# A change to a kernel

A Trainium2 kernel in raw Bass. Each change is traced through the code before it is run; then its result is given, and at the end why.

## The inputs

The reference program's inputs, by name, type and shape:

~~~text
x: float32 [8, 256, 512]
ctx_2048: float32 [8, 256, 512]
L0_attn_Wq: float32 [512, 2048]
L0_attn_Wk: float32 [512, 512]
L0_attn_Wv: float32 [512, 512]
L0_attn_Wo: float32 [2048, 512]
L0_attn_bo: float32 [512]
L0_xattn_ssm_kernel: float32 [32, 512]
L0_xattn_D: float32 [32]
L0_ffn_w_gate_up: float32 [4096, 512]
L0_ffn_w_proj: float32 [512, 2048]
~~~

## The kernel

This version passes the check below. Parts that the changes do not touch are left out, as marked.

~~~python
import itertools
from contextlib import ExitStack
import concourse.bass as bass
import numpy as np
from concourse import mybir
F32 = mybir.dt.float32
F16 = mybir.dt.float16
BF16 = mybir.dt.bfloat16
I32 = mybir.dt.int32
ALU = mybir.AluOpType
ACT = mybir.ActivationFunctionType
AX_X = mybir.AxisListType.X
AX_XY = mybir.AxisListType.XY
ABSMAX = bass.bass_isa.ReduceOp.absmax
P = 128
B, S, D = 8, 256, 512
TT = S // P
DB = D // P
NH, NG, DH = 32, 8, 64
# ... lines 20 to 22 left out
K_UNITS = KV // (2 * P)
UNITS = K_UNITS + NG
LATE = 3
EARLY = UNITS - LATE
CB = NH * DH // P
CAUSAL = S + P
HM, HD = 32, 8
ND = HD // 2
NP = HD * ND + HD // 2
WRAP = HD + ND - 1
LB = D // P
HID = 4 * D
HB = HID // P
GROUP = 64
AHEAD = 4
WQT = (2 * HID * D + D * HID) // (P * 512) // B
# ... lines 39 to 47 left out
RING = 3
# ... lines 49 to 53 left out
def decoder_layer(nc, x, ctx_pairs, wq, wk, wv, wo, bo, kern, dcoef, w_gu, w_p, rope_cos, rope_sin, key_bias, query_bias,
# ... lines 55 to 67 left out
    with ExitStack() as stack:
        def sem(name):
            return stack.enter_context(nc.semaphore(name))
        def sb_in(where):
            return lambda name, shape, dt=F32: where.enter_context(nc.sbuf_tensor(name, shape, dt))
        sb = sb_in(stack)
        bank = stack.enter_context(nc.psum_tensor("bank", [P, 8, 512], F32))
# ... lines 75 to 80 stand in the diff
        with ExitStack() as p1:
            sb1 = sb_in(p1)
            w_hi = sb1("w_hi", [P, DB, NH * DH + 2 * KV], F16)
# ... lines 84 to 86 left out
            xin = sb1("xin", [P, TT, D])
            parts = sb1("parts", [P, RING, 2, 2, S])
            halves = sb1("halves", [P, 2, 2, 2, S], F16)
            ctx_hi = sb1("ctx_hi", [P, CB, S], F16)
            ctx_lo = sb1("ctx_lo", [P, CB, S], F16)
            xres = sb1("xres", [P, TT, D])
# ... lines 93 to 116 left out
            gsum = sb1("gsum", [P, WQT, 512 // GROUP])
            gscale = sb1("gscale", [P, WQT, 512 // GROUP], BF16)
            gthr = sb1("gthr", [P, WQT, 512 // GROUP])
            w_bf = sb1("w_bf", [P, WQT, 512], BF16)
            wffn = sb1("wffn", [P, WQT, 512])
        with ExitStack() as p2:
# ... lines 123 to 130 stand in the diff
            cpair = sb2("cpair", [P, AHEAD, LB * B, WRAP])
            toep = sb2("toep", [P, AHEAD, D])
            outT = sb2("outT", [P, LB, B, HM, HD])
# ... lines 134 to 160 left out
        sc = region_c[:].rearrange("p (n c) -> p n c", n=3)
        sc_first = sc[:, :, 0:REP * S].rearrange("p n (h s) -> p n h s", h=REP)
        sc_second = sc[:, :, REP * S:].rearrange("p n (h s) -> p n h s", h=REP)
        bias_rows = slice(2 * HALF, 3 * HALF)
        key_bias_s = xres[:, 0, 0:S // 2].bitcast(F16)
        kpad = w_bf[0:HM].rearrange("p t n -> p (t n)").bitcast(F32)[:, 0:P + D]
# ... lines 167 to 172 stand in the diff
        k_cols, v_cols = slice(NH * DH, NH * DH + KV), slice(NH * DH + KV, NH * DH + 2 * KV)
        W_PIECES = {
            I_K: [(wk_raw, w_hi[:, :, k_cols], w_lo[:, :, k_cols])],
            I_V: [(wv_raw, w_hi[:, :, v_cols], w_lo[:, :, v_cols])],
            I_Q: [(wq_raw[:, :, c], w_hi[:, :, c], w_lo[:, :, c]) for c in q_cols],
            I_O: [(wo_raw[:, c % 2], wo_hi[:, rows, :], wo_lo[:, rows, :]) for c, rows in enumerate(o_rows)],
# ... lines 179 to 201 left out
        ln_step = sem("ln_step")
# ... lines 203 to 212 left out
        unit_hi_done = sem("unit_hi_done")
        unit_lo_done = sem("unit_lo_done")
        unit_stored = [sem(f"unit_stored{n}") for n in range(2)]
        unit_in = [sem(f"unit_in{n}") for n in range(UNITS)]
# ... lines 217 to 230 left out
        ctx_lo_done = sem("ctx_lo_done")
        pv_free = sem("pv_free")
# ... lines 233 to 238 stand in the diff
        spread_done = sem("spread_done")
        quant_stored = sem("quant_stored")
        x2r_in = sem("x2r_in")
# ... lines 242 to 278 left out
        STEPS = NG + 2
# ... lines 280 to 284 left out
        QUANT_STEPS = 11
        THRESHOLDS, DIGITS = 4, 8
        TURN = 512
# ... lines 288 to 296 left out
        def wait_apart(eng, signal, value):
            eng.wait_ge(signal, value)
            eng.sem_inc(passed, 1)
        block = stack.enter_context(nc.Block())
        @block.sync
        def _(sp):
            def load_x(b):
                sp.dma_start(xin[:], x_t[b]).then_inc(xin_in, 16)
            def load_residual(b):
                sp.dma_start(xres[:], x_t[b]).then_inc(xres_in, 16)
            def load_ffn(b):
                sp.dma_start(wffn[:, 0:GUT, :], gu_t[b]).then_inc(wffn_in, 16)
                sp.dma_start(wffn[:, GUT:WQT, :].rearrange("p a (c d) -> p (a c) d", d=S), p_t[b]).then_inc(wffn_in, 16)
            def store_ffn(b):
                sp.wait_ge(quant_step, QUANT_STEPS * (b + 1))
                sp.dma_start(guq_t[b], w_ternary[:, 0:GUT, :]).then_inc(quant_stored, 16)
                for t in range(WQT - GUT):
                    sp.dma_start(pq_t[b, :, 2 * t:2 * t + 2, :],
                                 w_ternary[:, GUT + t, :].rearrange("p (c d) -> p c d", d=S)).then_inc(quant_stored, 16)
            def store_x2(b):
                sp.wait_ge(x2_ready, TT * (b + 1))
                sp.dma_start(x2_t[b], xres[:]).then_inc(x2_stored, 16)
            def load_piece(n, dst, src):
                sp.dma_start(dst, src).then_inc(w_in[n], 16)
# ... lines 321 to 340 left out
            def store_unit(b, n):
                sp.wait_ge(unit_lo_done, UNITS * b + n + 1)
                sp.dma_start(halves_d[n].rearrange("c r j s -> (r j) c s"),
                             halves[:, n % 2].rearrange("p v a s -> p (v a) s")).then_inc(unit_stored[n % 2], 16)
# ... lines 345 to 359 left out
            def place_early(b):
                store_unit(b, 0)
                for n in range(1, EARLY):
                    store_unit(b, n)
                    place_unit(b, n - 1)
                place_unit(b, EARLY - 1)
# ... lines 366 to 388 left out
            place_early(1)
            def load_head(h, p):
# ... lines 391 to 399 stand in the diff
                    store_unit(b, n)
                    place_unit(b, n)
            def next_share(b):
                store_ffn(b - 1)
# ... lines 404 to 427 stand in the diff
            sp.wait_ge(y_filled, 1)
            for h in range(2, AHEAD):
# ... lines 430 to 434 left out
            with sp.Fori(0, B) as b:
                sp.wait_ge(y_done, TT * (b + 1))
                sp.dma_start(out_t[b], x2r[:, bass.ds(TT * b, TT), :]).then_inc(out_stored, 16)
            sp.wait_ge(out_stored, 16 * B)
        @block.tensor
        def _(pe):
# ... lines 441 to 455 left out
            def project(b, n):
                if n == 0:
                    pe.wait_ge(hT_lo_done, TT * (b + 1))
                elif 3 <= n < EARLY:
                    pe.wait_ge(unit_turned, UNITS * b + n - 2)
                elif n >= EARLY + TT:
                    pe.wait_ge(unit_turned, UNITS * b + n - 1)
                elif n >= EARLY:
                    pe.wait_ge(v_ready, TT * b + n - EARLY + 1)
# ... lines 465 to 476 left out
            def scores(b, g):
# ... lines 478 to 480 left out
                if g:
                    pe.wait_ge(tanh_done, NG * b + g)
                else:
                    pe.wait_ge(unit_turned, UNITS * b + EARLY)
# ... lines 485 to 490 left out
                both(bank[:, SC_BANKS[2], :], 1, slice(REP * g, REP * (g + 1)), slice(P, S)).then_inc(sc_filled, 1)
            def values(b, g, first):
                pe.wait_ge(masked, NG * b + g + 1)
# ... lines 494 to 496 left out
                for o in range(2):
                    if 2 * g + o >= 3:
                        pe.wait_ge(pv_free, 2 * NG * b + 2 * g + o - 2)
                    elif g == o == 0 and not first:
                        pe.wait_ge(pv_free, 2 * NG * b)
                    dst = bank[:, pv_bank(g, o), :].rearrange("p (h s) -> p h s", h=2)
# ... lines 503 to 562 left out
            def convolve(h, n):
                p = n % 2
                pe.wait_ge(kv_ready, h + 1)
                for l in range(LB):
                    dst = bank[:, 4 * p + l, :].rearrange("p (b c) -> p b c", c=HD * HD)[:, :, 0:NP]
# ... lines 568 to 600 left out
            def up(b, p, n, guarded):
# ... lines 602 to 605 left out
                for half in range(2):
                    for t in range(2):
                        dst = bank[:, 2 * half + n % 2, t * S:(t + 1) * S]
# ... lines 609 to 657 left out
        def _(act):
# ... lines 659 to 662 left out
            def take_values(b, i):
                act.wait_ge(v_filled, TT * b + i + 1)
                act.activation(v1[:, i, :, 0:DH], bank[:, WO_BANKS[i], :].rearrange("p (g c) -> p g c", g=NG),
                               ACT.Copy, scale=V_DOWN).then_inc(v_ready, 1)
            def high_weight(n, c):
                raw, hi, _ = W_PIECES[n][c]
                act.wait_ge(wscale_step, 4 * (n + 1))
                if n == I_O:
# ... lines 671 to 673 left out
                    act.copy(hi, raw).then_inc(w_hi_done, 1)
                else:
                    act.activation(hi, raw, ACT.Copy, scale=wscale[:, n:n + 1]).then_inc(w_hi_done, 1)
            def take_sums(b, g, first):
                for o in range(2):
                    act.wait_ge(pv_filled, 2 * (NG * b + g) + o + 1)
                    if o == 0 and (g or not first):
                        act.wait_ge(rsum_turned, NG * b + g)
                    last = act.copy(rsum[o * DH:(o + 1) * DH], bank[DH:P, pv_bank(g, o), :])
                last.then_inc(sums_copied, 1)
            def high_ctx(b, g, first):
                act.wait_ge(pv_free, 2 * (NG * b + g) + 2)
# ... lines 686 to 688 left out
            def high_unit(b, n, first=False):
                act.wait_ge(unit_summed, UNITS * b + n + 1)
                if n >= 2 or not first:
                    act.wait_ge(unit_stored[n % 2], 16 * (STORES * b + n // 2))
                act.copy(halves[:, n % 2, 0], parts[:, n % RING, 0]).then_inc(unit_hi_done, 1)
# ... lines 694 to 711 stand in the diff
                        act.wait_ge(tanh_done, NG * b + step + 1)
                        act.activation(s, s, ACT.Exp, scale=CAP).then_inc(exp_done, 1)
# ... lines 714 to 719 stand in the diff
                        take_sums(b, step - 2, first)
                    if 2 < step < 2 + LATE:
# ... lines 722 to 740 stand in the diff
            high_weight(I_V, 0)
            for c in range(Q_PIECES):
                high_weight(I_Q, c)
                if c == 1:
                    for n in range(K_UNITS):
                        high_unit(0, n, first=True)
            for n in range(K_UNITS, EARLY):
                high_unit(0, n, first=True)
            act.wait_ge(fills, 4)
            act.wait_ge(w_lo_done, FIRST[I_O])
            attend(0, first=True)
# ... lines 752 to 762 stand in the diff
                    src = bank[:, 4 + i, :].rearrange("p (l h r) -> p l h r", l=LB, r=HD)
                    heads = slice(i % TT * (HM // TT), (i % TT + 1) * (HM // TT))
                    dst = qT[:, :, bass.ds(2 * pair + i // TT, 1), heads, :].rearrange("p l a h r -> p l (a h) r")
                    act.copy(dst[:, :, :, 0:HD], src)
                    act.copy(dst[:, :, :, HD:WRAP], src[:, :, :, 0:WRAP - HD]).then_inc(qT_free, 1)
            act.wait_ge(quant_stored, QUANT_STORES * B)
            for n in range(TURNS):
# ... lines 770 to 772 left out
                if n < GU_TURNS:
                    rows = slice(n * TURN, (n + 1) * TURN)
                    act.dma_start_transpose(guT[:, :, rows], guq_d[rows]).then_inc(tern_in, 16)
# ... lines 776 to 778 left out
            def stage_out(b):
                act.copy(stage.rearrange("p l (h r) -> p l h r", r=HD),
                         outT[:, :, bass.ds(b, 1), :, :].rearrange("p l a h r -> p l (a h) r")).then_inc(staged, 1)
# ... lines 782 to 792 left out
            def high_hidden(b, p, q):
                act.wait_ge(hn_done, 4 * b + q + 1)
                act.copy(hn_hi[:, 4 * q:4 * q + 4, :], hid[:, p, 4 * q:4 * q + 4, :]).then_inc(hn_hi_done, 1)
# ... lines 796 to 820 left out
            ffn(B - 1, 1, last=True)
            for q in range(4):
# ... lines 823 to 839 stand in the diff
            def low(b, i):
                dve.wait_ge(hT_hi_done, TT * b + i + 1)
                dve.scalar_tensor_tensor(hT_lo[:, :, i * P:(i + 1) * P], bank[:, i, :].rearrange("p (k s) -> p k s", k=DB),
                                         ACT_SCALE, hT_hi[:, :, i * P:(i + 1) * P], ALU.mult, ALU.subtract
                                         ).then_inc(hT_lo_done, 1)
            def rotate(b, n, first=False):
                src = bank[:, unit_bank(n), :].rearrange("p (a s) -> p a s", a=2)
                slot = parts[:, n % RING]
                dve.wait_ge(unit_filled, UNITS * b + n + 1)
                if n >= RING or not first:
                    dve.wait_ge(unit_lo_done, UNITS * b + n - RING + 1 if n >= RING else UNITS * b)
                dve.tensor_tensor(slot[:, 0], src, cos_s[:].unsqueeze(1).to_broadcast([P, 2, S]), ALU.mult)
                dve.tensor_tensor(slot[:, 1], src[:, ::-1, :], sin_s[:], ALU.mult).then_inc(unit_turned, 1)
            def normalise(b, g, first):
                n = NG * b + g + 1
                if g or not first:
                    dve.wait_ge(pv_free, 2 * (NG * b + g))
# ... lines 857 to 861 left out
                dve.transpose(rsumT[:], rinv[:].unsqueeze(2).to_broadcast([P, 2 * S // SQ, SQ])).then_inc(rsum_done, 1)
                dve.wait_ge(rsum_done, n)
                if g >= 2:
                    dve.wait_ge(ctx_lo_done, NG * b + g - 1)
                elif g == 0 and not first:
                    dve.wait_ge(x2_ready, TT * b)
                for o in range(2):
                    rows = slice(o * DH, (o + 1) * DH)
                    dve.tensor_tensor(ctx32[rows, g % 2].rearrange("p h s -> p (h s)"), bank[0:DH, pv_bank(g, o), :],
                                      rsumT[rows], ALU.mult).then_inc(pv_free, 1)
            def output(b, i, dst=None):
# ... lines 873 to 879 left out
                dve.tensor_tensor(xres[:, i, :] if dst is None else dst, xres[:, i, :], scratch, ALU.add).then_inc(x2_ready, 1)
# ... lines 881 to 895 left out
            def find_scale(n):
# ... lines 897 to 906 left out
                dve.tensor_scalar(wscale[:, one], winv[:, one], W_TOP, None, ALU.mult).then_inc(wscale_step, 1)
            def low_weight(n, c):
                raw, hi, lo = W_PIECES[n][c]
                dve.wait_ge(w_hi_done, FIRST[n] + c + 1)
                dve.scalar_tensor_tensor(lo, raw, wscale[:, n:n + 1], hi, ALU.mult, ALU.subtract).then_inc(w_lo_done, 1)
            def weigh_wo(step):
# ... lines 913 to 916 left out
                    largest_of_pieces(I_O)
                if step == WO_SCALED:
# ... lines 919 to 929 stand in the diff
                dve.tensor_reduce(gsum[:], w_bf[:].rearrange("p t (n c) -> p t n c", c=GROUP), AX_X, ALU.add,
                                  apply_absolute_value=True).then_inc(quant_step, 1)
                dve.wait_ge(quant_step, base + 1)
                dve.tensor_scalar(gscale[:], gsum[:], 1.0 / GROUP, 1e-8, ALU.mult, ALU.max).then_inc(quant_step, 1)
                dve.wait_ge(quant_step, base + 2)
                dve.tensor_scalar(gthr[:], gscale[:], 257.0 / 512.0, None, ALU.mult).then_inc(quant_step, 1)
# ... lines 936 to 1001 stand in the diff
            find_scale(I_K)
            low_weight(I_K, 0)
            for i in range(TT):
                low(0, i)
# ... lines 1006 to 1015 left out
            dve.tensor_scalar(cap_scale[:], wpow[:, I_K:I_K + 1], wpow[:, I_Q:I_Q + 1], by / (DH ** 0.5 * CAP),
                              ALU.mult, ALU.mult).then_inc(undo_done, 1)
            dve.tensor_scalar(dist_scale[:], winv[:, I_K:I_K + 1], winv[:, I_Q:I_Q + 1], 1.0 / (by * BIAS_SCALE), ALU.mult, ALU.mult
                              ).then_inc(undo_done, 1)
# ... lines 1020 to 1028 stand in the diff
                              dist_scale[bias_rows], None, ALU.mult).then_inc(bias_done, 1)
            dve.wait_ge(kern_in, 32)
            dve.tensor_tensor(kpad[:, P:P + 1], kpad[:, P:P + 1], dcol[:], ALU.add).then_inc(kpad_step, 1)
            attend(0, first=True)
# ... lines 1033 to 1050 stand in the diff
                if n >= 2 * TT:
                    dve.wait_ge(qT_free, n - 2 * TT + 1)
                dve.tensor_scalar(hbuf[:, n % (2 * TT), :], x2r[:, n, :], ln2_mv[:, n, 0:1], ln2_rstd[:, n:n + 1],
                                  ALU.subtract, ALU.mult).then_inc(h2_done, 1)
            dve.wait_ge(qT_free, TT * B)
            dve.sem_inc(mix_done, 1)
            def mix(h, p, first=False):
# ... lines 1058 to 1060 left out
                q = qT[:, :, :, bass.ds(h, 1), :].rearrange("p l b a r -> p (l b) (a r)")
# ... lines 1062 to 1089 left out
            def residual(b):
                for i in range(TT):
                    tok = x2r[:, bass.ds(TT * b + i, 1), :].rearrange("p a d -> p (a d)")
# ... lines 1093 to 1099 stand in the diff
                    standardise(hbuf[:, i, :], tok, i, B + 2 + b, h3_done)
            def low3(b, p):
                for i in range(TT):
                    dve.wait_ge(h3_hi_done, TT * b + i + 1)
                    dve.scalar_tensor_tensor(h3_lo[:, p, :, i * P:(i + 1) * P], bank[:, 6 + i, :].rearrange("p (k s) -> p k s", k=DB),
                                             ACT_SCALE, h3_hi[:, p, :, i * P:(i + 1) * P], ALU.mult, ALU.subtract
                                             ).then_inc(h3_lo_done, 1)
            def gated(b, p, n):
                dve.wait_ge(silu_done, HB // 2 * b + n + 1)
                dve.scalar_tensor_tensor(hid[:, p, 2 * n:2 * n + 2, :].rearrange("p a s -> p (a s)"), bank[:, 2 + n % 2, :],
                                         1.0 / ACT_SCALE, silu[:, n % 2], ALU.mult, ALU.mult).then_inc(hid_done, 1)
            def mean_square(b):
# ... lines 1112 to 1114 left out
                dve.tensor_scalar(mean[:], sumT[:].rearrange("p (n c) -> p n c", c=SQ)[:, :, 0], 1.0 / (HID * ACT_SCALE ** 2),
                                  RMS_EPS / ACT_SCALE ** 2, ALU.mult, ALU.add).then_inc(mean_done, 1)
            def spread_rms(b):
                wait_apart(dve, rms_done, b + 1)
                dve.transpose(rmsT[:], rms[:].unsqueeze(2).to_broadcast([P, S // SQ, SQ])).then_inc(rms_turned, 1)
            def scaled(b, p, q):
# ... lines 1121 to 1124 left out
                dve.tensor_tensor(h, h, rmsT[:].unsqueeze(1).to_broadcast([P, 4, S]), ALU.mult).then_inc(hn_done, 1)
            def low_hidden(b, p, q):
                dve.wait_ge(hn_hi_done, 4 * b + q + 1)
                rows = slice(4 * q, 4 * q + 4)
                dve.tensor_tensor(hn_lo[:, rows, :], hid[:, p, rows, :], hn_hi[:, rows, :], ALU.subtract).then_inc(hn_lo_done, 1)
            def finish(b):
                for i in range(TT):
                    tok = x2r[:, bass.ds(TT * b + i, 1), :].rearrange("p a d -> p (a d)")
                    dve.wait_ge(down_filled, TT * b + i + 1)
                    dve.scalar_tensor_tensor(tok, bank[:, 4 + i, :], 1.0 / ACT_SCALE, tok, ALU.mult, ALU.add).then_inc(y_done, 1)
# ... lines 1135 to 1176 left out
        def _(pool):
            def deviation(n, steps=None, mv=ln_mv, var=ln_var, rstd=ln_rstd, tiles=slice(0, TT)):
                wait_apart(pool, ln_step, 2 * TT * (n + 1) if steps is None else steps)
                v, r = var[:, tiles], rstd[:, tiles]
                pool.tensor_scalar(v, mv[:, tiles, 1], LN_EPS, None, ALU.add).then_inc(var_done, 1)
                pool.wait_ge(var_done, n + 1)
                pool.tensor_tensor(r, v, exponent[:].to_broadcast([P, tiles.stop - tiles.start]), ALU.pow).then_inc(rstd_done, 1)
            def deviation3(b):
                deviation(B + 2 + b, 2 * TT * (2 * B + b + 1))
            def add_parts(b, n):
# ... lines 1187 to 1196 stand in the diff
                    last = pool.affine_select(s, s, pattern=[[0, REP], [1, P]],
                                              compare_op=ALU.is_ge, fill=0.0, base=0, channel_multiplier=-1)
                last.then_inc(masked, 1)
            def low_ctx(b, g):
                pool.wait_ge(ctx_hi_done, NG * b + g + 1)
                pool.tensor_tensor(ctx_lo[:, 2 * g:2 * g + 2, :], ctx32[:, g % 2], ctx_hi[:, 2 * g:2 * g + 2, :],
                                   ALU.subtract).then_inc(ctx_lo_done, 1)
# ... lines 1204 to 1206 left out
            def attend(b, first=False, last=False):
                for step in range(STEPS):
                    if step >= 4:
                        low_ctx(b, step - 4)
                    if 2 <= step < 2 + LATE:
# ... lines 1212 to 1221 stand in the diff
                        for c in range(2 * (step - WO_SCALED - 1), 2 * (step - WO_SCALED)):
                            raw, hi, lo = W_PIECES[I_O][c]
                            pool.wait_ge(w_hi_done, FIRST[I_O] + c + 1)
                            pool.tensor_tensor(lo, raw, hi, ALU.subtract).then_inc(wo_lo_done, 1)
# ... lines 1226 to 1236 stand in the diff
            pool.memset(k_low[P - HALF:], 0.0).then_inc(fills, 1)
            pool.wait_ge(fills, 3)
            pool.memset(q_high[P - HALF:], 0.0).then_inc(fills, 1)
            pool.wait_ge(fills, 4)
# ... lines 1241 to 1251 stand in the diff
            attend(B - 1, last=True)
            def products(n):
                p = n % 2
                c = cpair[:, n]
                ahead = bass.AP(c.tensor, c.offset, [c.ap[0], [WRAP, LB * B], [1, ND], [1, HD]])
                here = c[:, :, 0:HD].unsqueeze(2).to_broadcast([P, LB * B, ND, HD])
                pool.tensor_tensor(kv[:, p, :, 0:ND * HD].rearrange("p c (n r) -> p c n r", r=HD), here, ahead, ALU.mult)
                pool.tensor_tensor(kv[:, p, :, ND * HD:NP], c[:, :, 0:ND], c[:, :, ND:HD], ALU.mult).then_inc(kv_ready, 1)
            def halve(h, p):
                pool.wait_ge(y_free, h + 1)
                slots = prod[:, p]
# ... lines 1263 to 1272 stand in the diff
                pool.wait_ge(toep_in[n], 32)
                pool.wait_ge(y_filled, n - 1)
# ... lines 1275 to 1284 left out
            def accumulate(b, p, n):
# ... lines 1286 to 1288 left out
                else:
                    pool.wait_ge(sqsum_done, HB // 2 * b + n)
                    pool.tensor_tensor(sqsum[:, p], sqsum[:, p], square[:, n % 2], ALU.add).then_inc(sqsum_done, 1)
            def inverse_rms(b):
                pool.wait_ge(mean_done, b + 1)
                pool.tensor_tensor(rms[:], mean[:], exponent[:].to_broadcast([P, S // SQ]), ALU.pow).then_inc(rms_done, 1)
# ... lines 1295 to 1310 left out
def shape_constants():
# ... lines 1312 to 1320 left out
    at = np.arange(S, dtype=np.float64) - S // 2
# ... lines 1322 to 1326 left out
    return cos, sin, key_bias, query_bias, np.eye(P, dtype=np.float32)
# ... lines 1328 to 1348 left out
~~~

## The check

Each version is built for the chip and then run in the instruction-level simulator with its race detector on. The run must end, and the outputs must be finite and agree with the reference within bounds. A version can fail by a data race, a semaphore race, a deadlock, NaN or inf, wrong values, a read of memory that it has not written, or a refusal by the build. The simulator fills memory that was never written with NaN and refuses most reads of bytes that still belong to an earlier tile.

## Change 1, to the kernel above

~~~diff
--- before.py
+++ after.py
@@ -75,6 +75,8 @@
         ident_s = sb("ident_s", [P, P])
         ln_stats = sb("ln_stats", [P, TT, 6])
         ln_mv = sb("ln_mv", [P, TT, 2])
+        ln2_mv = sb("ln2_mv", [P, B * TT, 2])
+        x2_mv = sb("x2_mv", [P, TT, 2])
         ln_var = sb("ln_var", [P, TT])
         ln_rstd = sb("ln_rstd", [P, TT])
         exponent = sb("exponent", [P, 1])
@@ -123,8 +125,6 @@
             sb2 = sb_in(p2)
             x2r = sb2("x2r", [P, B * TT, D])
             hbuf = sb2("hbuf", [P, 2 * TT, D])
-            ln2_stats = sb2("ln2_stats", [P, B * TT, 6])
-            ln2_mv = sb2("ln2_mv", [P, B * TT, 2])
             ln2_var = sb2("ln2_var", [P, B * TT])
             ln2_rstd = sb2("ln2_rstd", [P, B * TT])
             kv = sb2("kv", [P, 2, LB * B, NP])
@@ -167,6 +167,8 @@
         wffn_parts = wffn[:].rearrange("p t n -> p (t n)").bitcast(BF16).rearrange("p (v t n) -> p v t n", v=2, t=WQT)
         wo_raw = wffn[:, 0:4].rearrange("p (v c) n -> p v c n", v=2)
         w_by, w_ternary = wffn_parts[:, 0], wffn_parts[:, 1]
+        CUT_SLOT = 2
+        w_cut = sc[:, CUT_SLOT].bitcast(BF16).rearrange("p (t n) -> p t n", t=WQT)
         I_K, I_V, I_Q, I_O = range(4)
         q_cols = [slice(c * (NH * DH // Q_PIECES), (c + 1) * (NH * DH // Q_PIECES)) for c in range(Q_PIECES)]
         o_rows = [slice(c * (CB // O_PIECES), (c + 1) * (CB // O_PIECES)) for c in range(O_PIECES)]
@@ -233,6 +235,7 @@
         wo_filled = sem("wo_filled")
         wo_undone = sem("wo_undone")
         x2_ready = sem("x2_ready")
+        x2_mv_done = sem("x2_mv_done")
         x2_stored = sem("x2_stored")
         w_rounded = sem("w_rounded")
         quant_step = sem("quant_step")
@@ -391,9 +394,9 @@
                 src = bass.AP(kpad_d.tensor, h * (P + D) + 1, [[1, P], [1, D]])
                 sp.dma_start(toep[:, p, :], src).then_inc(toep_in[p], 16)
                 sp.dma_start(cpair[:, p], ctx_pairs[h]).then_inc(toep_in[p], 16)
-            def next_residual(b):
-                store_x2(b - 1)
+            def next_residual(b, seen):
                 sp.wait_ge(x2_stored, 16 * b)
+                sp.wait_ge(ln_step, seen)
                 load_residual(b)
             def late_units(b):
                 for n in range(EARLY, UNITS):
@@ -404,24 +407,27 @@
                 sp.wait_ge(quant_stored, QUANT_STORES * b)
                 load_ffn(b)
             with sp.Fori(1, B - 2) as b:
-                next_residual(b)
+                store_x2(b - 1)
+                next_share(b)
                 late_units(b)
-                next_share(b)
+                next_residual(b, 4 * TT * (b + 1))
                 sp.wait_ge(t_filled, TT * (b + 2))
                 load_x(b + 2)
                 place_early(b + 1)
-            next_residual(B - 2)
-            late_units(B - 2)
-            next_share(B - 2)
-            place_early(B - 1)
-            next_residual(B - 1)
-            late_units(B - 1)
+            for b in range(B - 2, B):
+                store_x2(b - 1)
+                next_share(b)
+                late_units(b)
+                if b < B - 1:
+                    next_residual(b, 4 * TT * (b + 1))
+                    place_early(b + 1)
+                else:
+                    next_residual(b, 4 * TT * b + 2 * TT)
             def load_x2(tiles):
                 rows = x2_d[tiles.start * P:tiles.stop * P]
                 sp.dma_start(x2r[:, tiles, :], rows.rearrange("(n p) d -> p n d", p=P)).then_inc(x2r_in, 16)
             sp.wait_ge(unit_filled, UNITS * B)
             load_x2(slice(0, (B - 1) * TT))
-            next_share(B - 1)
             for h in range(2):
                 load_head(h, h)
             store_ffn(B - 1)
@@ -694,18 +700,18 @@
             def round_share(f):
                 act.wait_ge(wffn_in, 32 * (f + 1))
                 act.copy(w_bf[:], wffn[:]).then_inc(w_rounded, 1)
-            def spread(f, what, step, part=None):
-                rows = slice(0, WQT) if part is None else slice(part * (WQT // 2), (part + 1) * (WQT // 2))
+            def spread(f, what, dst, step, part):
+                rows = slice(part * (WQT // 2), (part + 1) * (WQT // 2))
                 act.wait_ge(quant_step, QUANT_STEPS * f + step)
-                act.copy(w_by[:, rows].rearrange("p t (n c) -> p t n c", c=GROUP),
-                         what[:, rows].unsqueeze(3).to_broadcast([P, rows.stop - rows.start, 512 // GROUP, GROUP])
+                act.copy(dst[:, rows].rearrange("p t (n c) -> p t n c", c=GROUP),
+                         what[:, rows].unsqueeze(3).to_broadcast([P, WQT // 2, 512 // GROUP, GROUP])
                          ).then_inc(spread_done, 1)
             def attend(b, first=False, last=False):
                 for step in range(STEPS):
-                    if step < TT:
-                        take_values(b, step)
                     if step < NG:
                         s = sc[:, step % 3]
+                        if step == CUT_SLOT and not first:
+                            act.wait_ge(quant_step, QUANT_STEPS * (b - 1) + DIGITS)
                         act.wait_ge(sc_filled, NG * b + step + 1)
                         act.activation(s.rearrange("p (n c) -> p n c", n=3), bank[:, 0:3, :], ACT.Tanh, scale=cap_scale[:]
                                        ).then_inc(tanh_done, 1)
@@ -714,6 +720,8 @@
                     elif step == NG and not last:
                         for i in range(TT):
                             high(b + 1, i)
+                    if step < TT:
+                        take_values(b, step)
                     if step == 2:
                         high_unit(b, EARLY)
                     if step >= 2:
@@ -722,19 +730,33 @@
                         high_unit(b, EARLY + step - 2)
                     if step >= 3:
                         high_ctx(b, step - 3, first)
-                    if step in (0, 1) and not first:
-                        spread(b - 1, gthr, THRESHOLDS, step)
-                    if step in (5, 6) and not first:
-                        spread(b - 1, gscale, DIGITS, step - 5)
+                    if step == NG and not first and not last:
+                        round_share(b)
+                    if last and step == 5:
+                        round_share(b)
+                    if last and 6 <= step < 8:
+                        spread(b, gthr, w_by, THRESHOLDS, step - 6)
+                    if last and step >= 8:
+                        spread(b, gscale, w_by, DIGITS, step - 8)
                     if first and WO_SCALED < step <= WO_SCALED + O_PIECES // 2:
                         for c in range(2):
                             high_weight(I_O, 2 * (step - WO_SCALED - 1) + c)
                 high_ctx(b, NG - 1, first)
-                if not last:
-                    for n in range(EARLY):
-                        high_unit(b + 1, n)
-                        if n == EARLY - 2:
-                            round_share(b)
+                if last:
+                    return
+                for n in range(EARLY):
+                    high_unit(b + 1, n)
+                    if 1 <= n < 3 and not first:
+                        spread(b, gthr, w_cut, THRESHOLDS, n - 1)
+                    elif 3 <= n < 5 and not first:
+                        spread(b, gscale, w_by, THRESHOLDS, n - 3)
+                    elif n == EARLY - 2 and first:
+                        round_share(b)
+                if first:
+                    for part in range(2):
+                        spread(b, gthr, w_cut, THRESHOLDS, part)
+                    for part in range(2):
+                        spread(b, gscale, w_by, THRESHOLDS, part)
             high_weight(I_K, 0)
             for i in range(TT):
                 high(0, i)
@@ -752,11 +774,6 @@
             with act.Fori(1, B - 1) as b:
                 attend(b)
             attend(B - 1, last=True)
-            round_share(B - 1)
-            for part in range(2):
-                spread(B - 1, gthr, THRESHOLDS, part)
-            for part in range(2):
-                spread(B - 1, gscale, DIGITS, part)
             with act.Fori(0, B // 2) as pair:
                 for i in range(2 * TT):
                     act.wait_ge(t2_filled, 2 * TT * pair + i + 1)
@@ -823,17 +840,17 @@
                 high_hidden(B - 1, 1, q)
         @block.vector
         def _(dve):
-            def statistics(src, i, n):
+            def statistics(src, i, n, mv):
                 dve.bn_stats(ln_stats[:, i, :], src).then_inc(ln_step, 1)
                 wait_apart(dve, ln_step, 2 * n + 1)
-                dve.bn_aggr(ln_mv[:, i, :], ln_stats[:, i, :]).then_inc(ln_step, 1)
+                dve.bn_aggr(mv, ln_stats[:, i, :]).then_inc(ln_step, 1)
             def standardise(dst, src, i, n, done):
                 dve.wait_ge(rstd_done, n + 1)
                 dve.tensor_scalar(dst, src, ln_mv[:, i, 0:1], ln_rstd[:, i:i + 1], ALU.subtract, ALU.mult).then_inc(done, 1)
-            def prepare(b):
+            def prepare(b, at):
                 dve.wait_ge(xin_in, 16 * (b + 1))
                 for i in range(TT):
-                    statistics(xin[:, i, :], i, TT * b + i)
+                    statistics(xin[:, i, :], i, at + i, ln_mv[:, i, :])
             def prepared(b):
                 for i in range(TT):
                     standardise(xin[:, i, :], xin[:, i, :], i, b, ln_done)
@@ -919,11 +936,11 @@
                     find_scale(I_O)
                     dve.tensor_scalar(undo_o[:], wpow[:, I_V:I_V + 1], wpow[:, I_O:I_O + 1],
                                       1.0 / (ACT_SCALE * W_TOP * W_TOP * V_DOWN), ALU.mult, ALU.mult).then_inc(undo_done, 1)
-            def statistics2(n):
-                step = 2 * B * TT + 2 * n
-                dve.bn_stats(ln2_stats[:, n, :], x2r[:, n, :]).then_inc(ln_step, 1)
-                dve.wait_ge(ln_step, step + 1)
-                dve.bn_aggr(ln2_mv[:, n, :], ln2_stats[:, n, :]).then_inc(ln_step, 1)
+            def statistics_of_x2(b, at):
+                for i in range(TT):
+                    statistics(xres[:, i, :], i, at + i, x2_mv[:, i, :])
+                wait_apart(dve, ln_step, 2 * (at + TT))
+                dve.tensor_copy(ln2_mv[:, bass.ds(TT * b, TT), :], x2_mv[:]).then_inc(x2_mv_done, 1)
             def find_thresholds(f):
                 base = QUANT_STEPS * f
                 dve.wait_ge(w_rounded, f + 1)
@@ -936,66 +953,75 @@
                 dve.wait_ge(quant_step, base + 3)
                 cut = gthr[:].bitcast(I32)
                 dve.tensor_scalar(cut, cut, -0x10000, None, ALU.bitwise_and).then_inc(quant_step, 1)
-            def find_digits(f, part):
+            def find_digits(f, part, cut):
                 base = QUANT_STEPS * f
                 if part == 0:
                     dve.wait_ge(spread_done, 4 * f + 2)
-                    dve.tensor_tensor(w_ternary, w_bf[:], w_by, ALU.is_gt).then_inc(quant_step, 1)
-                elif part == 1:
+                    dve.tensor_tensor(w_ternary, w_bf[:], cut, ALU.is_gt).then_inc(quant_step, 1)
                     dve.wait_ge(quant_step, base + THRESHOLDS + 1)
-                    dve.tensor_tensor(w_by, w_bf[:], w_by, ALU.add).then_inc(quant_step, 1)
+                    dve.tensor_tensor(cut, w_bf[:], cut, ALU.add).then_inc(quant_step, 1)
+                else:
                     dve.wait_ge(quant_step, base + THRESHOLDS + 2)
-                    dve.tensor_scalar(w_by, w_by, 0.0, None, ALU.is_lt).then_inc(quant_step, 1)
-                else:
+                    dve.tensor_scalar(cut, cut, 0.0, None, ALU.is_lt).then_inc(quant_step, 1)
                     dve.wait_ge(quant_step, base + THRESHOLDS + 3)
-                    dve.tensor_tensor(w_ternary, w_ternary, w_by, ALU.subtract).then_inc(quant_step, 1)
-            def scale_digits(f, part):
+                    dve.tensor_tensor(w_ternary, w_ternary, cut, ALU.subtract).then_inc(quant_step, 1)
+            def scale_digits(f):
                 base = QUANT_STEPS * f
-                if part == 0:
-                    dve.wait_ge(spread_done, 4 * f + 4)
-                    dve.tensor_tensor(w_ternary, w_ternary, w_by, ALU.mult).then_inc(quant_step, 1)
-                elif part == 1:
-                    dve.wait_ge(quant_step, base + DIGITS + 1)
-                    dve.tensor_tensor(w_by, w_ternary, w_bf[:], ALU.subtract).then_inc(quant_step, 1)
-                else:
-                    dve.wait_ge(quant_step, base + DIGITS + 2)
-                    dve.tensor_tensor(w_ternary, w_bf[:], w_by, ALU.add).then_inc(quant_step, 1)
+                dve.wait_ge(quant_step, base + DIGITS)
+                dve.wait_ge(spread_done, 4 * f + 4)
+                dve.tensor_tensor(w_ternary, w_ternary, w_by, ALU.mult).then_inc(quant_step, 1)
+                dve.wait_ge(quant_step, base + DIGITS + 1)
+                dve.tensor_tensor(w_by, w_ternary, w_bf[:], ALU.subtract).then_inc(quant_step, 1)
+                dve.wait_ge(quant_step, base + DIGITS + 2)
+                dve.tensor_tensor(w_ternary, w_bf[:], w_by, ALU.add).then_inc(quant_step, 1)
+            def low_unit(b, n):
+                dve.wait_ge(unit_hi_done, UNITS * b + n + 1)
+                dve.tensor_tensor(halves[:, n % 2, 1], parts[:, n % RING, 0], halves[:, n % 2, 0], ALU.subtract
+                                  ).then_inc(unit_lo_done, 1)
             def attend(b, first=False, last=False):
                 for step in range(STEPS):
-                    if step == 0 and not first:
-                        find_thresholds(b - 1)
+                    if step < 2 and not first:
+                        find_digits(b - 1, step, w_cut)
+                    if step == 1 and not first:
+                        scale_digits(b - 1)
                     if step == 2:
                         rotate(b, EARLY)
+                    if step == NG and not last:
+                        for i in range(TT):
+                            low(b + 1, i)
+                    if step == NG + 1 and not first and not last:
+                        find_thresholds(b)
                     if step >= 2:
                         normalise(b, step - 2, first)
                     if 2 <= step < 1 + LATE:
                         rotate(b, EARLY + step - 1)
-                    if 3 <= step < 6 and not first:
-                        find_digits(b - 1, step - 3)
-                    if 7 <= step < 10 and not first:
-                        scale_digits(b - 1, step - 7)
+                    if 2 <= step < 2 + LATE:
+                        low_unit(b, EARLY + step - 2)
                     if first:
                         weigh_wo(step)
                     if step == 5 and not last:
-                        prepare(b + 1)
+                        prepare(b + 1, TT if first else 2 * TT * b)
                     if step == 6 and not last:
                         prepared(b + 1)
-                    if step == NG and not last:
-                        for i in range(TT):
-                            low(b + 1, i)
-                    if last and step >= STEPS - B + 1:
-                        if step == STEPS - B + 1:
-                            dve.wait_ge(x2r_in, 16)
-                        for n in range(TT):
-                            statistics2(TT * (step - STEPS + B - 1) + n)
+                    if last and step == 5:
+                        find_thresholds(b)
+                    if last and 7 <= step < 9:
+                        find_digits(b, step - 7, w_by)
+                    if step == 7 and not first:
+                        statistics_of_x2(b - 1, 2 * TT * b + (0 if last else TT))
                 if not last:
                     for n in range(EARLY):
                         rotate(b + 1, n)
+                        if n:
+                            low_unit(b + 1, n - 1)
                         if n == (EARLY - 1 if first else 2):
                             for i in range(TT):
                                 output(b, i)
+                    low_unit(b + 1, EARLY - 1)
+                    if first:
+                        find_thresholds(b)
             dve.memset(q_high[bias_rows], 0.0).then_inc(cleared, 1)
-            prepare(0)
+            prepare(0, 0)
             largest_of_piece(I_K, 0)
             prepared(0)
             largest_of_piece(I_V, 0)
@@ -1020,9 +1046,13 @@
             dve.memset(kpad[:, 0:P], 0.0).then_inc(kpad_step, 1)
             for c in range(Q_PIECES):
                 low_weight(I_Q, c)
+                if c == 1:
+                    low_unit(0, 0)
                 if c >= 1:
                     for n in range(2 * c, min(2 * c + 2, EARLY)):
                         rotate(0, n, first=True)
+                        low_unit(0, n - 1)
+            low_unit(0, EARLY - 1)
             dve.wait_ge(consts_in, 16 * N_CONST)
             dve.wait_ge(undo_done, 2)
             dve.tensor_scalar(k_low[bias_rows], key_bias_s[bias_rows].unsqueeze(1).to_broadcast([HALF, NG, S]),
@@ -1033,18 +1063,16 @@
             with dve.Fori(1, B - 1) as b:
                 attend(b)
             attend(B - 1, last=True)
-            find_thresholds(B - 1)
-            for part in range(3):
-                find_digits(B - 1, part)
-            for part in range(3):
-                scale_digits(B - 1, part)
+            scale_digits(B - 1)
             for i in range(TT):
                 output(B - 1, i, x2r[:, (B - 1) * TT + i, :])
             for i in range(TT):
                 dve.wait_ge(x2_ready, TT * (B - 1) + i + 1)
-                statistics2((B - 1) * TT + i)
+                n = (B - 1) * TT + i
+                statistics(x2r[:, n, :], i, (2 * B - 1) * TT + i, ln2_mv[:, n, :])
             for n in range(B * TT):
                 if n == 0:
+                    dve.wait_ge(x2r_in, 16)
                     dve.wait_ge(rstd_done, B + 1)
                 if n == (B - 1) * TT:
                     dve.wait_ge(rstd_done, B + 2)
@@ -1093,7 +1121,7 @@
                     dve.wait_ge(to_filled, TT * b + i + 1)
                     dve.tensor_tensor(tok, bank[:, 6 + i, :], tok, ALU.add).then_inc(x3_done, 1)
                     wait_apart(dve, x3_done, TT * b + i + 1)
-                    statistics(tok, i, 2 * B * TT + TT * b + i)
+                    statistics(tok, i, 2 * B * TT + TT * b + i, ln_mv[:, i, :])
             def residual_standardised(b):
                 for i in range(TT):
                     tok = x2r[:, bass.ds(TT * b + i, 1), :].rearrange("p a d -> p (a d)")
@@ -1187,10 +1215,6 @@
                 slot = parts[:, n % RING]
                 pool.wait_ge(unit_turned, UNITS * b + n + 1)
                 pool.tensor_tensor(slot[:, 0], slot[:, 0], slot[:, 1], ALU.add).then_inc(unit_summed, 1)
-            def low_unit(b, n):
-                pool.wait_ge(unit_hi_done, UNITS * b + n + 1)
-                pool.tensor_tensor(halves[:, n % 2, 1], parts[:, n % RING, 0], halves[:, n % 2, 0], ALU.subtract
-                                   ).then_inc(unit_lo_done, 1)
             def mask(b, g):
                 wait_apart(pool, exp_done, NG * b + g + 1)
                 for s in (sc_first[:, g % 3, :, 0:P], sc_second[:, g % 3]):
@@ -1212,10 +1236,8 @@
                         add_parts(b, EARLY + step - 2)
                     if step < NG:
                         mask(b, step)
-                    if 2 <= step < 2 + LATE:
-                        low_unit(b, EARLY + step - 2)
                     if step == 6 and not last:
-                        deviation(b + 1)
+                        deviation(b + 1, 4 * TT if first else 4 * TT * b + 2 * TT)
                     if step == WO_SCALED - 1 and first:
                         largest(I_O)
                     if first and WO_SCALED < step <= WO_SCALED + O_PIECES // 2:
@@ -1226,11 +1248,8 @@
                 for g in range(STEPS - 4, NG):
                     low_ctx(b, g)
                 if not last:
-                    add_parts(b + 1, 0)
-                    for n in range(1, EARLY):
+                    for n in range(EARLY):
                         add_parts(b + 1, n)
-                        low_unit(b + 1, n - 1)
-                    low_unit(b + 1, EARLY - 1)
             pool.memset(exponent[:], -0.5).then_inc(fills, 1)
             pool.memset(v1[:, :, :, DH:P], 1.0).then_inc(fills, 1)
             pool.wait_ge(fills, 2)
@@ -1241,11 +1260,8 @@
             deviation(0)
             for n in (I_K, I_V, I_Q):
                 largest(n)
-            add_parts(0, 0)
-            for n in range(1, EARLY):
+            for n in range(EARLY):
                 add_parts(0, n)
-                low_unit(0, n - 1)
-            low_unit(0, EARLY - 1)
             attend(0, first=True)
             with pool.Fori(1, B - 1) as b:
                 attend(b)
@@ -1263,10 +1279,11 @@
                 pool.tensor_tensor(slots[:, :, 0:ND * HD], slots[:, :, 0:ND * HD], slots[:, :, ND * HD:], ALU.add
                                    ).then_inc(halved, 1)
             early, rest = slice(0, (B - 1) * TT), slice((B - 1) * TT, B * TT)
-            deviation(B, 2 * (B * TT + early.stop), ln2_mv, ln2_var, ln2_rstd, early)
+            pool.wait_ge(x2_mv_done, B - 1)
+            deviation(B, 4 * (B * TT) - 2 * TT, ln2_mv, ln2_var, ln2_rstd, early)
             pool.wait_ge(toep_in[0], 32)
             products(0)
-            deviation(B + 1, 2 * (B * TT + rest.stop), ln2_mv, ln2_var, ln2_rstd, rest)
+            deviation(B + 1, 4 * (B * TT), ln2_mv, ln2_var, ln2_rstd, rest)
             pool.wait_ge(toep_in[1], 32)
             products(1)
             for n in range(2, AHEAD):
~~~

### Trace

1. The hunks in diff order:
 - `ln2_mv` moves from p2 to the outer stack and `x2_mv` is new. `ln2_stats` goes.
 - `w_cut` is a BF16 view of `sc` slot 2, and `x2_mv_done` is a new semaphore.
 - SP: `next_share` moves before `late_units`, and `next_residual` moves after them with a wait on `ln_step`. `load_head` moves ahead in time.
 - ACT: `spread` takes a target, `take_values` follows the exp, and `round_share` and the spreads are rescheduled.
 - DVE: x2 statistics come from `xres`; digits take two parts; `low_unit` arrives; `low` and `find_thresholds` move.
 - Pool: `low_unit` leaves and the `ln_step` targets change.

2. Size of `w_cut`. WQT = 48/8 = 6, so `w_bf` holds 6*512 BF16 = 6144 bytes. A slot of `sc` is filled from `bank[:, 0:3, :]`, 1536 elements, or 6144 bytes if fp32. The dtype line of `region_c` is left out; the sizes agree for fp32.

3. Does `w_cut` overwrite a live slot 2? Steps 0 to 7 use slots 0,1,2,0,1,2,0,1, so group 5 is its last user. The spreads come after `high_ctx(b, NG - 1)`, which waits `pv_free` for group 7. That implies PE finished group 5 and its mask. The other direction: `find_digits(b - 1, ...)` at steps 0 and 1 reads and writes `w_cut`, while ACT's next slot-2 tanh waits `QUANT_STEPS * (b - 1) + DIGITS`. Increments are 4 thresholds, 5 and 6 in part 0, 7 and 8 in part 1. Value 8 is the last use of `cut`. Closed both ways.

4. `spread_done` and the scale spread. Order is gthr twice, then gscale twice, matching waits 4f+2 and 4f+4. gscale is ready at count 2, and ACT waits 4. `w_by` aliases `wffn`; its only pending reader is `round_share(b)`, whose `w_rounded` feeds `find_thresholds`, hence count 4. Next `find_thresholds(b)` at step 9 overwrites gthr and gscale after DVE waited 4(b-1)+4 at step 1. `w_bf` is rewritten at step 8 only after `wffn_in` 32(b+1), behind `quant_stored` for the old share, behind quant 11b.

5. The last block, b=7. ACT rounds at step 5; SP's `next_share(7)` needs quant 77, from DVE step 1. DVE thresholds at step 5, ACT spreads at 6 and 7, DVE digits at 7 and 8, ACT scale spreads at 8 and 9. DVE's part 1 at step 8 follows `normalise(6)`, whose sums ACT copies before its spread at step 8. No cycle. `w_by` as the cut is finished at DIGITS, before gscale overwrites it. `scale_digits` gives 9, 10, 11.

6. `ln_step` counts. `prepare(0)`: 4. In attend(0), `at`=2: 8, and pool waits 4*TT = 8. At b=1, prepare at 4 gives 12, with pool waiting 8+4 = 12; x2 at 6 gives 16, with SP waiting 4*2*2 = 16. At b=6, start is 48, prepare 52, x2 56, SP 56. At b=7 there is no prepare: x2 at 28 gives 60, with SP waiting 56+4 = 60. Final tiles use 30 and 31, reaching 64. Pool waits 60 and 64. The residual base 2*B*TT = 32 agrees.

7. Is `xres` ready and stable for `statistics_of_x2`? Output writes it on DVE. A same-engine read needs a wait, which `normalise(b, 0)` supplies at step 2 by `x2_ready` >= 2b. The refill waits for both the store and `ln_step`. `bn_aggr` to `tensor_copy` has its own wait at 2*(at+TT). Seven copies occur for b=1..7, and pool waits `x2_mv_done` 7 before reading `ln2_mv`. The last two tiles are covered by 64.

8. `low_unit` on DVE. It reads `parts` that pool wrote. ACT waits `unit_summed` and then increments `unit_hi_done`, ordering DVE transitively. The `halves` reuse is covered by ACT's `unit_stored` wait. Step 2 does rotate 7, then 8, then low 7; step 3 rotate 9, low 8; step 4 low 9. Rotate 9 needs low 6, done in the tail. In the tail, output at n=2 follows low 1 and needs nothing from low 2.

9. Startup. If Q_PIECES is 4, c=1 does low 0, rotate 2, low 1, rotate 3, low 2. Low 2 needs ACT's `high_unit(0,2)`, after all Q high pieces. Those pieces wait on scales, not on later DVE work. It also needs unit 0 stored, enabled by low 0. The SP startup order is left out. The old rotate(0,5) already needed the same unit at c=2, so only a shorter interval is new.

10. Could the SP reorder block the projections? `next_share(b)` waits 11b, reached at DVE step 1, which needs only spreads from ACT's previous tail. Late units follow. `next_residual(b)` waits step 7, and its consumer, output, is in the tail. No cycle appears.

11. `take_values` after exp. ACT step 0 now waits `sc_filled` first. `scores(b,0)` waits only `unit_turned` as printed. If PE placed `project(b, EARLY)` before scores 0, or `project(b, EARLY + 1)` before scores 1, it would hang. PE's attend order is left out; the verdict cannot rest on it.

12. `low` before `normalise(6)` at step 8: ACT already ran `high` before `take_sums(6)`, so `normalise(6)` already depended on it. `find_thresholds` before `normalise(7)` needs ACT step 8, which does not need group 7. Closed.

13. Overlap of p1 and p2. p2 tensors after `hbuf` shift 512 bytes down relative to p1. `load_x2` keeps its wait on `unit_filled`. `load_head` now follows `ln_step` 60 instead of a later quant wait, but still comes after all late unit stores, so `parts` and projection inputs are dead. The exact order of lines 84 to 86 is left out. The outer stack gains 144 bytes of tensors.

14. Operands: DVE subtract to F16 in SBUF and small copies are legal. The riskiest new access is ACT's spread into slot 2, closed by `pv_free` before and the DIGITS wait after. What remains is the unprinted PE order and buffer placement. The forecast is a pass.

Verdict before the run: it passes the check (chance of passing: 77 in 100).

### Result

The version passed the check. It also gave the right result on a Trainium2 chip.

## Why change 1 passed

A near version deadlocked:

~~~text
DeadlockException: Deadlock detected!
simulate(): machine quiescent with 48 timeline(s) still parked — deadlock:
  core 0 I-2081: parked on SemWait { wait: SyncWait { sync_type: semaphore, id: 167, ant_name: Some("pv_free"), wait_mode: sem_ge_imm, wait_value: Some(117), wait_reg: None }, receive_overhead_ns: 29 }
  core 0 I-456: parked on SemWait { wait: SyncWait { sync_type: semaphore, id: 139, ant_name: Some("unit_lo_done"), wait_mode: sem_ge_imm, wait_value: Some(80), wait_reg: None }, receive_overhead_ns: 0 }
  core 0 I-5151: parked on SemWait { wait: SyncWait { sync_type: semaphore, id: 162, ant_name: Some("rsum_turned"), wait_mode: sem_ge_imm, wa
~~~

From that version to this one (the hunks that bear on the fault; 11 others are left out):

~~~diff
--- before.py
+++ after.py
@@ -407,17 +408,20 @@
                 load_ffn(b)
             with sp.Fori(1, B - 2) as b:
-                next_residual(b)
+                store_x2(b - 1)
                 next_share(b)
                 late_units(b)
+                next_residual(b, 4 * TT * (b + 1))
                 sp.wait_ge(t_filled, TT * (b + 2))
                 load_x(b + 2)
                 place_early(b + 1)
-            next_residual(B - 2)
-            next_share(B - 2)
-            late_units(B - 2)
-            place_early(B - 1)
-            next_residual(B - 1)
-            next_share(B - 1)
-            late_units(B - 1)
+            for b in range(B - 2, B):
+                store_x2(b - 1)
+                next_share(b)
+                late_units(b)
+                if b < B - 1:
+                    next_residual(b, 4 * TT * (b + 1))
+                    place_early(b + 1)
+                else:
+                    next_residual(b, 4 * TT * b + 2 * TT)
             def load_x2(tiles):
                 rows = x2_d[tiles.start * P:tiles.stop * P]
@@ -1004,9 +1008,6 @@
                     if last and 7 <= step < 9:
                         find_digits(b, step - 7, w_by)
-                    if last and step >= STEPS - B + 1:
-                        if step == STEPS - B + 1:
-                            dve.wait_ge(x2r_in, 16)
-                        for n in range(TT):
-                            statistics2(TT * (step - STEPS + B - 1) + n)
+                    if step == 7 and not first:
+                        statistics_of_x2(b - 1, 2 * TT * b + (0 if last else TT))
                 if not last:
                     for n in range(EARLY):
@@ -1068,7 +1069,9 @@
             for i in range(TT):
                 dve.wait_ge(x2_ready, TT * (B - 1) + i + 1)
-                statistics2((B - 1) * TT + i)
+                n = (B - 1) * TT + i
+                statistics(x2r[:, n, :], i, (2 * B - 1) * TT + i, ln2_mv[:, n, :])
             for n in range(B * TT):
                 if n == 0:
+                    dve.wait_ge(x2r_in, 16)
                     dve.wait_ge(rstd_done, B + 1)
                 if n == (B - 1) * TT:
~~~

The easiest break is the last block, where DVE now runs `low_unit`. SP issues `load_x2` only after `late_units(B - 1)`, whose last store waits `unit_lo_done` at UNITS * B.

In the near version, DVE in `attend(B - 1)` met `dve.wait_ge(x2r_in, 16)` at step STEPS - B + 1 = 3. `low_unit(7, 9)` comes at step 4. The cycle is: DVE waits for SP's load, and SP waits for DVE's low part.

The message agrees. `unit_lo_done` 80 is the last unit's store with UNITS = 10. `pv_free` 117 is PE's `2 * NG * b + 2 * g + o - 2` with b = 7, g = 3, o = 1. `normalise` of group 1 at step 3 leaves 116, and group 2 belongs to step 4. The message prints neither DVE's wait nor a value for `rsum_turned`, so the `x2r_in` link is read from the code.

This version takes statistics from `xres` at step 7, without `x2r_in`, and waits for that load only at `n == 0` of the standardising loop after `attend`. The passing kernel had the step-3 wait too, but Pool ran `low_unit` and `rotate` of unit 9 came before the wait.

The rule is from the code: an in-order queue must not wait for a load gated by its own later instruction.

The trace in hindsight. The forecast was right. The trace never takes up the moved `dve.wait_ge(x2r_in, 16)`, the place where the near version hung. Step 5 finds no cycle in the last block, and step 8 places low 9 at step 4, but neither joins that to SP's `load_x2`. Step 6's counts recount correctly: 16 at b = 1, 56 at b = 6, 60 at b = 7, then 64.

Step 11 rested on PE's left-out order, step 9 on a guessed `Q_PIECES`, step 2 on the dtype of `region_c`, and step 13 on unprinted placement. The pass settles that none of these fails the check. The correct chip run adds a right result there.

To carry over. When work moves to another engine's in-order queue, list the waits already standing earlier in that queue and follow each to its producer, checking that the producer does not need the moved work, above all in the last trip, where extra waits apply.
